# A change to a kernel

A Trainium2 kernel in Tile. Each change is traced through the code before it is run; then its result is given, and at the end why.

## The inputs

From the reference program:

~~~python
kernel_name = 'mk_xattn_ffn_d4_seqx_r8_e91ff7'
~~~

The reference program's inputs, by name, type and shape:

~~~text
x: float32 [128, 64, 128]
ctx_1024: float32 [128, 64, 128]
mask_Bx1xSxS2_if1: int32 [128, 1, 64, 64]
mask_Bx1x1xS2_bk0: bool [128, 1, 1, 64]
mask_Bx1xSxS2_ik1: int32 [128, 1, 64, 64]
mask_BxSxS2_ik1: int32 [128, 64, 64]
L0_xattn_W_q: float32 [128, 128]
L0_xattn_b_q: float32 [128]
L0_xattn_W_k: float32 [128, 128]
L0_xattn_b_k: float32 [128]
L0_xattn_W_v: float32 [128, 128]
L0_xattn_b_v: float32 [128]
L0_xattn_W_o: float32 [128, 128]
L0_xattn_b_o: float32 [128]
L0_ffn_gate_w: float32 [128, 8]
L0_ffn_gate_b: float32 [8]
L0_ffn_expert_w: float32 [8, 128, 128]
L0_ffn_expert_b: float32 [8, 128]
L1_xattn_Wq: float32 [128, 128]
L1_xattn_Wk: float32 [128, 128]
L1_xattn_Wv: float32 [128, 128]
L1_xattn_Wo: float32 [128, 128]
L1_xattn_rel_bias: float32 [16, 32]
L1_ffn_gate_w: float32 [2, 128]
L1_ffn_w1: float32 [2, 128, 512]
L1_ffn_b1: float32 [2, 512]
L1_ffn_w2: float32 [2, 512, 128]
L1_ffn_b2: float32 [2, 128]
L1_ffn_sw1: float32 [128, 512]
L1_ffn_sb1: float32 [512]
L1_ffn_sw2: float32 [512, 128]
L1_ffn_sb2: float32 [128]
L2_xattn_Wq: float32 [128, 128]
L2_xattn_bq: float32 [128]
L2_xattn_Wk: float32 [128, 128]
L2_xattn_bk: float32 [128]
L2_xattn_Wv: float32 [128, 128]
L2_xattn_bv: float32 [128]
L2_xattn_Wo: float32 [128, 128]
L2_xattn_bo: float32 [128]
L2_ffn_router_w: float32 [7, 128]
L2_ffn_routing_bias: float32 [7]
L2_ffn_sw1: float32 [352, 128]
L2_ffn_sw2: float32 [128, 352]
L2_ffn_sw3: float32 [352, 128]
L2_ffn_ew1: float32 [7, 352, 128]
L2_ffn_ew2: float32 [7, 128, 352]
L2_ffn_ew3: float32 [7, 352, 128]
L3_xattn_gamma: float32 [128]
L3_xattn_beta: float32 [128]
L3_ffn_Wq: float32 [4, 128, 128]
L3_ffn_bq: float32 [4, 128]
L3_ffn_Wk: float32 [4, 128, 128]
L3_ffn_bk: float32 [4, 128]
L3_ffn_Wv: float32 [4, 128, 128]
L3_ffn_bv: float32 [4, 128]
L3_ffn_Wg1: float32 [128, 128]
L3_ffn_bg1: float32 [128]
L3_ffn_Wg2: float32 [128, 4]
L3_ffn_bg2: float32 [4]
L3_ffn_Wo: float32 [128, 128]
L3_ffn_bo: float32 [128]
~~~

## The kernel

This version passes the check below. Parts that the changes do not touch are left out, as marked.

~~~python
import math
from contextlib import ExitStack
import numpy as np
import concourse.bass as bass
import concourse.tile as tile
from concourse import mybir
from concourse.masks import make_identity
from concourse._compat import with_exitstack
F32 = mybir.dt.float32
I32 = mybir.dt.int32
U8 = mybir.dt.uint8
BF16 = mybir.dt.bfloat16
AF = mybir.ActivationFunctionType
ALU = mybir.AluOpType
AX = mybir.AxisListType
PSUM = bass.MemoryType.PSUM
P = 128
S = 64
D = 128
H = 16
DK = 8
NB = 128
NPAIR = NB // 2
TP = 4
NG = NPAIR // TP
GB = 2 * TP
GT = GB * S
VC = 96
EPS = 1e-5
NEG = -float(2**100)
# ... lines 31 to 33 left out
R_LEN = 1171
C_BQ0, C_BK0, C_BV0, C_BQ2, C_BK2, C_BG1, C_B1, C_LEN = 0, 1, 2, 3, 4, 5, 6, 18
M_L0, M_L1, M_L2, M_E0, M_L3, M_LEN = 0, 4, 8, 12, 20, 34
FW = 3072
# ... lines 38 to 50 stand in the diff
        self.slot = None
        self.uses = 0
        self.end = 0.0
        self.full, self.parts, self.readers = [], [], []
class Op:
    def __init__(self, durs, fn, pri, lat, mode, port):
        self.durs, self.fn, self.pri, self.lat, self.mode, self.port = durs, fn, pri, lat, mode, port
        self.eng = next(iter(durs)) if len(durs) == 1 else None
        self.deps, self.succ, self.res = set(), [], []
    def emit(self):
        return self.fn() if len(self.durs) == 1 else self.fn(self.eng)
class Plan:
# ... lines 63 to 74 stand in the diff
            deps.update(x.full)
            deps.update(x.parts)
        for x in w:
            deps.update(x.full)
            deps.update(x.parts)
            deps.update(x.readers)
        for x in p:
            deps.update(x.full)
            deps.update(x.readers)
        for x in r:
            x.readers.append(o)
        for x in w:
            x.full, x.parts, x.readers = [o], [], []
        for x in p:
            x.parts.append(o)
        deps.discard(o)
        for x in {id(x): x for x in (*r, *w, *p, *hold)}.values():
            if x.tag is not None:
                x.uses += 1
                o.res.append(x)
        self.ops.append(o)
        return o
    def order(self):
        ready = [[] for _ in range(5)]
        free = [0.0] * 5
        mode = None
# ... lines 101 to 111 left out
        while len(done) < len(self.ops):
            best = None
            for e in range(5):
                cands, lo = [], None
                for o in ready[e]:
# ... lines 117 to 136 left out
                            break
                        t = max(t, f[n - 1])
                    if t is None:
                        continue
# ... lines 141 to 147 stand in the diff
            assert best is not None, "no op can start"
            _, t, e, o = best
            for n in o.durs:
                ready[n].remove(o)
# ... lines 152 to 157 left out
            o.eng = e
            free[e] = t + o.durs[e]
            if e == PE:
                mode = o.mode
# ... lines 162 to 177 left out
def kernel_body(ctx: ExitStack, tc: tile.TileContext, a: dict, out: bass.AP):
    nc = tc.nc
    V, A, G, T, SY = nc.vector, nc.scalar, nc.gpsimd, nc.tensor, nc.sync
    const = ctx.enter_context(tc.tile_pool(name="const", bufs=1))
    psum = ctx.enter_context(tc.tile_pool(name="psum", bufs=1, space=PSUM))
    def bc(ap, axis, shape):
        return ap.unsqueeze(axis).to_broadcast(shape)
    def sb(name, shape, dt=F32):
        return const.tile(shape, dt, name=name)
    ident = sb("ident", [P, P])
    ones = sb("ones", [P, P])
    cst = sb("cst", [P, 8])
    cols = sb("cols", [P, C_LEN])
    rows = sb("rows", [P, R_LEN])
    mats = sb("mats", [P, M_L3, P])
    expb = sb("expb", [8, D])
# ... lines 194 to 233 stand in the diff
    vaugs = [sb(f"vaug{i}", [P, 2 * GB * VC + 8]) for i in range(2)]
    counts = {t: n for t, (n, _) in spec.items()}
    kinds["h"] = [hbig[:, i, :] for i in range(NH)]
    kinds["h3"], kinds["hx"] = kinds["h"][:6], kinds["h"][6:]
    kinds["h2"] = [hbig[:, i, :] for i in range(NH // 2, NH)]
    hflat = hbig.rearrange("p n c -> p (n c)")
    kinds["wt"] = [hflat[:, i * EW : (i + 1) * EW] for i in range(3)]
# ... lines 241 to 243 left out
    kinds["b"] = [psum.tile([P, GT], F32, name=f"b{i}") for i in range(4)]
    kinds["S"] = [psum.tile([P, 4, GT], F32, name="S")]
    kinds["kv"] = [None, None]
    kinds["turn"] = [None]
    for t in ("h", "h2", "h3", "hx", "wt", "gg", "mw", "b", "S", "kv", "turn"):
        counts[t] = len(kinds[t])
    plan = Plan(counts, 2)
    op = plan.op
    def tl(r):
        return kinds[r.tag][r.slot]
    def g4(ap):
        return ap.rearrange("p (t d) -> p t d", t=TP)
    def tok_major(ap, g, i):
        return ap[g * GB : (g + 1) * GB].rearrange("(t i) q k -> i q t k", i=2)[i]
    X = [Res() for _ in range(NG)]
# ... lines 259 to 266 stand in the diff
            SY.dma_start(out=d, in_=s_)
        return op(SP, 0.68 * n, fn, r=r, w=w, p=p, pri=pri, lat=lat, **kw)
    def mats_in(lo, hi):
        return a["mats"][lo:hi].rearrange("n p d -> p n d")
    def setup():
        make_identity(nc, ident)
# ... lines 273 to 278 stand in the diff
            G.memset(oaug[64:128, n + 8 : n + 16], 1.0)
    C = W["cst"]
    op(POOL, 2.0, setup, p=[C], pri=-9)
    for i in range(2):
        op(POOL, 2.0, lambda i=i: G.memset(kbds[i], 0.0), w=[KB[i]], pri=-8)
        op(DVE, 1.0, lambda i=i: V.memset(vaugs[i], 0.0), w=[VA[i]], pri=-8)
    dma(cst, a["cst"], p=[C], pri=-9)
    dma(cols, a["cols"], p=[C], pri=-9)
    dma(mats[:, M_L0:M_L1], mats_in(M_L0, M_L1), w=[W["m0"]], pri=-9, lat=4)
# ... lines 288 to 291 left out
    op(DVE, 0.3, scale_bq, r=[C], p=[W["bq"]], pri=-9)
# ... lines 293 to 298 left out
    dma(rows, a["rows"].partition_broadcast(P), w=[W["rows"]], pri=-1, lat=4)
    dma(mats[:, M_E0:M_L3], mats_in(M_E0, M_L3), w=[W["e0"]], pri=1, lat=5)
    dma(expb, a["expert_b"], p=[W["e0"]], pri=1)
    dma(gws, a["gws"], p=[W["misc"]], pri=1)
    dma(mats[:, M_L1:M_L2], mats_in(M_L1, M_L2), w=[W["m1"]], pri=9, lat=4)
    dma(fw[:, 0:1536], a["l1_w1"], p=[W["fw"]], pri=16, lat=6)
    dma(
        fw[:, 1536:3072].rearrange("p (c d) -> p c d", d=D),
        a["l1_w2"].rearrange("(c p) d -> p c d", p=P), p=[W["fw"]], pri=16, lat=6,
    )
# ... lines 309 to 317 stand in the diff
    op(DVE, 0.6, b2_row, w=[W["rows"]], pri=-4)
    pbv = Res("b")
    op(
        PE, 0.25,
        lambda: T.matmul(
            tl(pbv)[:, 0:D], lhsT=cols[:, C_BV0 : C_BV0 + 1].to_broadcast([P, P]), rhs=mats[:, M_L0 + 3, :],
            start=True, stop=True,
        ),
        r=[C, W["m0"]], w=[pbv], pri=-5, mode="f",
# ... lines 327 to 344 left out
        op(PE, 4.0, rel_mm, r=[relr, rbr], w=[pb], pri=40, mode="s")
# ... lines 346 to 353 left out
    def stats(g, pri, src=None, dst=None, R=None, M=None):
# ... lines 355 to 357 left out
        def fn():
            s_ = tl(st).rearrange("p (t k) -> p t k", t=TP)
            for t in range(TP):
                V.bn_stats(s_[:, t, :], y()[:, t, :])
            for t in range(TP):
                V.bn_aggr(m[:, g, t, :], s_[:, t, :])
        op(DVE, 1.15, fn, r=[X[g] if R is None else R, st], w=[MV[g] if M is None else M], pri=pri)
    def pow_rs(g, pri, m, dst, M, R):
        def fn():
            G.tensor_scalar(ve[:, g, :], m[:, g, :, 1], EPS, None, ALU.add)
            G.tensor_tensor(dst[:, g, :], ve[:, g, :], mhalf.to_broadcast([P, TP]), ALU.pow)
            if dst is rstd:
                G.tensor_scalar(ve[:, g, :], m[:, g, :, 0], -1.0, None, ALU.mult)
                G.tensor_tensor(nmr[:, g, :], ve[:, g, :], rstd[:, g, :], ALU.mult)
        op(POOL, 1.8 if dst is rstd else 1.3, fn, r=[M, C], w=[R], pri=pri)
    def ln_stats(g, pri):
        pow_rs(g, pri, mv, rstd, MV[g], RS[g])
    def ln_xn(g, pri, after=(), hold=(), tag="xn"):
        xn = Res(tag)
        def fn(e):
            y = g4(tl(xn))
            for t in range(TP):
                n = slice(t, t + 1)
                if e == ACT:
                    A.activation(
                        y[:, t, :], xg[g][:, t, :], AF.Identity, bias=nmr[:, g, n], scale=rstd[:, g, n]
                    )
                else:
                    V.tensor_scalar(
                        y[:, t, :], xg[g][:, t, :], mv[:, g, t, 0:1], rstd[:, g, n], ALU.subtract, ALU.mult
                    )
        op(
            ACT, 1.6, fn, r=[X[g], RS[g], MV[g]], w=[xn], hold=hold, pri=pri, after=after, alt=[(DVE, 1.3)], port=True
        )
        return xn
    def transpose4(src, dst, pri):
        b = Res("b")
        def fn():
            y = g4(tl(src))
            for t in range(TP):
                T.transpose(tl(b)[:, t * P : (t + 1) * P], y[:, t, :], ident)
        op(PE, 0.46, fn, r=[src, C], w=[b], hold=[dst], pri=pri, mode="f")
        return b
    def copy_out(b, dst, pri, scale=None):
        def fn(e):
            if e == DVE:
                V.tensor_scalar(tl(dst), tl(b), 1.0 if scale is None else scale, None, ALU.mult)
            elif scale is None:
                A.copy(tl(dst), tl(b))
            else:
                A.activation(tl(dst), tl(b), AF.Copy, scale=scale)
        op(ACT, 0.6, fn, r=[b], w=[dst], pri=pri, alt=[(DVE, 0.7)])
    def layer_norm(g, pri, tag, scale=None, after=(), hold=()):
        ln_stats(g, pri)
        xn = ln_xn(g, pri, after, hold)
        xnT = Res(tag)
# ... lines 414 to 428 left out
    def proj(w, wr, src, dst, pri, bias_=None, scale=1.0, extra=()):
# ... lines 430 to 434 left out
        def fn(e):
            if e == DVE:
                V.tensor_scalar(tl(dst), tl(b), scale, 0.0 if bias_ is None else bias_, ALU.mult, ALU.add)
            elif bias_ is None:
                A.activation(tl(dst), tl(b), AF.Copy, scale=scale)
            else:
                A.activation(tl(dst), tl(b), AF.Identity, bias=bias_, scale=scale)
        op(ACT, 0.69, fn, r=[b, W["bq"]], w=[dst], pri=pri, alt=[(DVE, 0.75)])
    def fill_kbd(k, kv, kb, pri):
        def fn():
            kbd = kbds[kv.slot]
            for t in range(4):
                SY.dma_start(
                    out=kbd.rearrange("(n t) e c -> t n e c", t=4)[t][:, t, :],
                    in_=tl(k).rearrange("(n t) c -> t n c", t=4)[t],
                )
        op(SP, 2.7, fn, r=[k, *KB], w=[kb], hold=[kv], pri=pri, lat=2.2)
# ... lines 452 to 454 left out
    def vproj(srcs, ws, wr, kv, va, pri, extra=()):
        b = Res("b")
        n = len(srcs)
        def fn():
            for bb in range(GB):
                for e in range(n):
                    for par in range(2):
                        T.matmul(
                            tl(b)[64 * par : 64 * par + 64, bb * 64 : bb * 64 + 64],
                            lhsT=tl(srcs[e])[:, bb * 64 : bb * 64 + 64],
                            rhs=ws[e][:, par * 64 : par * 64 + 64],
                            start=(e == 0),
                            stop=(e == n - 1),
                        )
# ... lines 469 to 476 left out
    def vproj_by_batch(src, w, wr, kv, va, pri, bias_off, extra=()):
        b = Res("b")
        def fn():
            for n in range(TP):
                for i in range(2):
                    bb = 2 * n + i
                    T.matmul(
                        tl(b)[64 * i : 64 * i + 64, n * P : (n + 1) * P],
                        lhsT=tl(src)[:, bb * 64 : bb * 64 + 64], rhs=w, start=True, stop=True,
                    )
        op(PE, 0.9, fn, r=[src, wr, *extra], w=[b], hold=[kv], pri=pri, mode="c")
# ... lines 488 to 500 left out
        op(DVE, 1.5, evac, r=[b, W["rows"], *VA], w=[va], hold=[kv], pri=pri)
    def scores(q, kv, kb, v, pri, keymask=None):
        sc = Res("S")
        def fn():
            ps, qT, kbd = tl(sc), tl(q), kbds[kv.slot]
            if keymask is not None:
                km = tl(keymask).bitcast(BF16).rearrange("p (b k) -> p b k", k=S)
                for i in range(2):
                    for r in range(4):
                        row = slice(32 * r, 32 * r + 1)
                        T.matmul(
                            ps[64 * i : 64 * i + 64, r, :],
                            lhsT=ones_bf[row, :],
                            rhs=bc(km[row, 4 * v + i : 4 * v + i + 3 : 2, :], 2, [1, 2, 4, S]),
                            start=True,
                            stop=False,
                        )
            for u in range(2):
                for i in range(2):
                    b = 4 * v + 2 * u + i
                    for r in range(4):
                        row = slice(32 * r, 32 * r + 32)
                        T.matmul(
                            ps[64 * i : 64 * i + 64, r, u * 256 : u * 256 + 256],
                            lhsT=qT[row, 64 * b : 64 * b + 64],
                            rhs=kbd[row, :, 64 * b : 64 * b + 64],
                            start=keymask is None,
                            stop=keymask is None or u == 1,
                        )
        extra = [] if keymask is None else [keymask, C]
        op(PE, 0.92 if keymask is None else 1.17, fn, r=[q, kb, *extra], w=[sc], hold=[kv], pri=pri, mode="s")
# ... lines 532 to 536 left out
    def maximum(s, pri, src=None):
        mxr = Res("mx")
        R = s if src is None else src
        def fn():
            y = tl(R) if src is None else tl(R).rearrange("p r c -> p (r c)")
            V.tensor_reduce(tl(mxr), heads(y), AX.X, ALU.max)
        op(DVE, 2.22, fn, r=[R], w=[mxr], pri=pri)
# ... lines 544 to 548 left out
        def fn():
            for c in range(4):
                h = slice(c * n, c * n + n)
                y = heads(tl(s))[:, h, :]
                G.tensor_tensor(y, y, bc(tl(mxr)[:, h], 2, [P, n, S]), ALU.subtract)
        op(POOL, 3.9, fn, r=[mxr], w=[s], pri=pri)
    def attend(s, kv, va, v, pri):
        po = Res("b", acc=True)
        for u in range(2):
            ps = []
            for p in range(2):
                b, pT = Res("b"), Res("p")
                def tr(u=u, p=p, b=b):
# ... lines 562 to 592 left out
        def fn():
            V.reciprocal(tl(ri), tl(po)[:, 256:512])
            V.tensor_tensor(tl(oT)[:, 256 * v : 256 * v + 256], tl(po)[:, 0:256], tl(ri), ALU.mult)
        op(DVE, 2.15, fn, r=[po, ri], p=[oT], pri=pri)
    def product(s, kv, va, v, oT, pri):
        po = (Res("b"), Res("b"))
        def fn():
            for u in range(2):
                for t in range(4):
                    for r in range(4):
                        for i in range(2):
                            w0 = ((2 * v + u) * 4 + r) * VC + 8 * ((0, 5, 8, 1)[t] + i)
                            c = ((2 * r + u) * 4 + t) * S
                            row = slice(64 * i, 64 * i + 64)
                            T.matmul(
                                tl(po[i])[32 * r : 32 * r + 32, u * S : (u + 1) * S],
                                lhsT=vaugs[kv.slot][row, w0 : w0 + 32],
                                rhs=tl(s)[row, c : c + S],
                                start=(t == 0),
                                stop=(t == 3),
                            )
        op(PE, 1.3, fn, r=[s, va], w=po, hold=[kv, oT], pri=pri, mode="w")
# ... lines 615 to 621 left out
    def out_proj(g, oT, wo, wr, pri, last=False):
        py = Res("b")
        def fn():
            for t in range(TP):
                T.matmul(
                    tl(py)[:, t * P : (t + 1) * P], lhsT=tl(oT)[:, t * P : (t + 1) * P], rhs=wo, start=True, stop=True
                )
        op(PE, 0.89, fn, r=[oT, wr], w=[py], pri=pri, mode="f")
# ... lines 630 to 640 left out
    mark = {}
    def attention(g, layer, pri):
        gate = mark.get((g, layer), mark.get("ahead", ()))
        c = load_ctxT(g, pri, gate)
        kv = Res("kv")
        kb, va = Res(), Res()
        W_ = W[f"m{layer}"]
        m0 = (M_L0, M_L1, M_L2)[layer]
# ... lines 649 to 657 left out
        _, xnT = layer_norm(g, pri, "xnT", after=(*c.full, *m.full, *m.parts), hold=[kv])
# ... lines 659 to 679 left out
        bq = None if layer == 1 else bqs[:, n : n + 1]
# ... lines 681 to 690 left out
        for v in range(2):
# ... lines 692 to 705 left out
            elif layer == 1:
                op(
                    DVE, 2.3,
                    lambda sc=sc, s=s: V.tensor_tensor(
# ... lines 710 to 736 left out
    def l0f(g, pri):
        _, xnT = layer_norm(g, pri, "fx")
        mark[(g, 1)] = (plan.ops[-1],)
        pg, gt = Res("b"), Res("gt")
        def gate():
# ... lines 742 to 746 left out
        op(PE, 0.9, gate, r=[xnT, W["misc"]], w=[pg], hold=[gt], pri=pri, mode="f")
        full = [P, TP, 8]
        def parts():
# ... lines 750 to 772 left out
        op(DVE, 0.6, g1, r=[W["rows"]], w=[gt, pg], pri=pri)
        op(ACT, 0.23, lambda: A.activation(raw(), raw(), AF.Exp), w=[pg], pri=pri)
        op(DVE, 1.65, g2, w=[gt, pg], pri=pri)
        pw, wT = Res("b"), Res("fm")
        def tr():
# ... lines 778 to 780 left out
        op(PE, 0.46, tr, r=[gt, C], w=[pw], hold=[wT], pri=pri, mode="f")
# ... lines 782 to 789 left out
        op(PE, 1.0, eb, r=[wT, W["e0"]], w=[pb], pri=pri, mode="f")
# ... lines 791 to 811 left out
    def l1f(g, pri):
        xn, xnT = layer_norm(g, pri, "fx")
        mark[(g, 2)] = (plan.ops[-1],)
        add_row(g, R_B20, pri)
        pg, gt = Res("b"), Res("gt")
        def gate():
# ... lines 818 to 822 left out
        op(PE, 0.9, gate, r=[xnT, W["misc"]], w=[pg], hold=[gt], pri=pri, mode="f")
# ... lines 824 to 829 left out
        op(DVE, 0.35, choose, r=[pg], w=[gt], pri=pri)
# ... lines 831 to 846 left out
        for idx, n in enumerate((8, 9, 10, 11, 4, 5, 6, 7, 0, 1, 2, 3)):
            src = (m0T, m1T, xnT)[n // 4]
# ... lines 849 to 864 left out
        py = Res("b", acc=True)
        for t in range(TP):
            def down(t=t):
                for n in range(12):
                    T.matmul(
                        tl(py)[:, t * P : (t + 1) * P], lhsT=tl(hs[n])[:, t * P : (t + 1) * P], rhs=w2f[:, n, :],
                        start=(n == 0), stop=(n == 11),
                    )
            op(PE, 2.76, down, r=[*hs.values(), W["fw"]], p=[py], pri=pri, mode="f")
        mark.setdefault("l1f", []).append(plan.ops[-1])
# ... lines 875 to 880 stand in the diff
            for t in range(TP):
                T.matmul(
# ... lines 883 to 989 stand in the diff
        for c in range(3):
            n = min(P, HID - c * P)
            pa, pc, sl, h = Res("b"), Res("b"), Res("fm"), Res("h2")
            hs.append(h)
            for ps, off in ((pa, 0), (pc, HID)):
                op(
                    PE, 0.855 * nt / 4,
                    lambda ps=ps, off=off, c=c, n=n: T.matmul(
                        tl(ps)[0:n, 0:m], lhsT=w()[:, off + c * P : off + c * P + n], rhs=tl(xT)[:, 0:m],
# ... lines 999 to 1014 left out
        py = Res("b", acc=True)
        for t in range(nt):
            def down(t=t):
                w2 = w()[:, 2 * HID : EW].rearrange("p (c d) -> p c d", d=D)
                for c in range(3):
                    n = min(P, HID - c * P)
                    T.matmul(
                        tl(py)[:, t * P : (t + 1) * P], lhsT=tl(hs[c])[0:n, t * P : (t + 1) * P],
                        rhs=w2[0:n, c, :], start=(c == 0), stop=(c == 2),
                    )
# ... lines 1025 to 1034 stand in the diff
                V.scalar_tensor_tensor(
# ... lines 1036 to 1065 stand in the diff
        yg = Res("k")
        for t in range(TP):
            n = TP * g + t
            op(
# ... lines 1070 to 1086 stand in the diff
        cv = Res("fx")
        for i in range(2):
            for n in range(2):
                b0 = g * GB + 4 * n + 2 * i
                dma(
# ... lines 1092 to 1095 left out
                    p=[cv], pri=pri, lat=3.0, after=mark["gate3"],
                )
        c = load_ctxT(g, pri, mark["gate3"])
        _, xnT = layer_norm(g, pri, "xnT", scale=1.0 / math.sqrt(D))
# ... lines 1100 to 1110 left out
        op(PE, 0.6, sc, r=[xnT, c], w=[b], hold=[s], pri=pri, mode="c")
        full = [P, TP, S]
# ... lines 1113 to 1127 left out
        def sums():
            V.tensor_reduce(tl(sm)[:, 0:TP], g4(tl(s)), AX.X, ALU.add)
            V.reciprocal(tl(sm)[:, 0:TP], tl(sm)[:, 0:TP])
        op(DVE, 0.6, sums, r=[s], w=[sm], pri=pri)
        pt, pT = Res("b"), Res("p")
        def tr():
            for n in range(2):
                T.transpose(tl(pt)[:, n * P : (n + 1) * P], tl(s)[:, n * P : (n + 1) * P], ident)
        op(PE, 0.23, tr, r=[s, C], w=[pt], hold=[pT], pri=pri, mode="f")
        op(ACT, 0.37, lambda: A.copy(tl(pT)[:, 0:256], tl(pt)[:, 0:256]), r=[pt], w=[pT], pri=pri)
        pos_, y = (Res("b"), Res("b")), Res("o")
# ... lines 1139 to 1150 left out
        op(PE, 1.0, av, r=[pT, cv], w=pos_, hold=[y], pri=pri, mode="v")
# ... lines 1152 to 1161 left out
        stats(g, pri, src=lambda: g4(tl(y)), dst=mv3, R=y, M=M3)
# ... lines 1163 to 1169 left out
        op(DVE, 1.3, norm, r=[R3, M3], w=[y], pri=pri)
# ... lines 1171 to 1180 left out
    def mix(gs, pri):
        nb = GB * len(gs)
        after = (*mark["gate3"], *mark.get("mixed", ()))
        xnTs, pooled = [], Res("gg")
        for n, g in enumerate(gs):
            _, xnT = layer_norm(g, pri, "h3", after=after)
# ... lines 1187 to 1232 left out
        op(DVE, 2.3, choose, r=[pg, W["rows"], C], w=[sel], pri=pri)
        op(ACT, 0.2, lambda: A.activation(cells()[1][3], cells()[1][3], AF.Exp), w=[sel], pri=pri)
        def weigh():
# ... lines 1236 to 1241 left out
            dg = tl(pooled)[0:nb, 64 : 64 + 4 * nb].rearrange("p (e b) -> p e b", e=4)
            for e in range(4):
                V.tensor_scalar(dg[:, e, :], ident[0:nb, 0:nb], wm[:, e : e + 1], None, ALU.mult)
        op(DVE, 1.5, weigh, r=[C], w=[sel, pooled], pri=pri)
# ... lines 1246 to 1257 left out
        op(PE, 0.4, b3mm, r=[pooled, W["misc2"]], w=[pb], pri=pri, mode="f")
# ... lines 1259 to 1265 left out
        mixw = Res("mw")
# ... lines 1267 to 1270 left out
        op(DVE, 0.7, put, r=[pb, pd], w=[mixw], pri=pri)
        mark["mixed"] = mixw.full
        return xnTs, mixw, nb
    def l3f(g, n, xnT, mixw, nb, pri):
        def b3T(i):
            return tl(mixw)[:, i * nb + GB * n : i * nb + GB * n + GB]
# ... lines 1277 to 1279 left out
        kv = Res("kv")
        kb, va = Res(), Res()
        for e in range(4):
            xe = Res("hx")
            op(
                POOL, 1.1,
                lambda e=e, xe=xe: G.tensor_tensor(
# ... lines 1287 to 1293 stand in the diff
        for i, (dst, w0) in enumerate(((q, q0), (k, k0))):
            b = Res("b", acc=True)
            for e in range(4):
                op(
                    PE, 0.86,
                    lambda e=e, w0=w0, b=b: T.matmul(
                        tl(b), lhsT=l3m[:, w0 + e, :], rhs=tl(xs[e]), start=(e == 0), stop=(e == 3)
                    ),
                    r=[xs[e], W["l3"]], p=[b], hold=[dst], pri=pri, mode="f",
# ... lines 1303 to 1314 left out
        for v in range(2):
            sc = scores(q, kv, kb, v, pri)
            s = Res("s")
            if v == 0:
                mxr = maximum(s, pri, src=sc)
                op(
                    DVE, 2.4,
                    lambda sc=sc, s=s, mxr=mxr: V.tensor_tensor(
# ... lines 1323 to 1335 left out
            po = attend(s, kv, va, v, pri)
            normalise(po, oT, v, pri)
        def b_v(e):
            y = tl(oT).rearrange("p (b q) -> p b q", q=S)
            (G if e == POOL else V).tensor_tensor(y, y, bc(b3T(2), 2, v3_), ALU.add)
        op(POOL, 1.2, b_v, r=[mixw], w=[oT], pri=pri, alt=[(DVE, 0.7)], port=True)
# ... lines 1342 to 1354 stand in the diff
                attention(g, part, pri)
    dma(
        fw[:, 0 : 14 * P].rearrange("p (n d) -> p n d", d=P), mats_in(M_L3, M_LEN), w=[W["fw"], W["l3"]],
# ... lines 1358 to 1379 stand in the diff
            o.emit()
def _relative_one_hot():
    hot = np.zeros((32, 127), np.float32)
    bounds = [8, 12, 16, 23, 32, 46]
# ... lines 1384 to 1389 left out
def _constants():
    return np.tile(np.arange(8, 0, -1, dtype=np.float32), (P, 1))
# ... lines 1392 to 1397 left out
def _layouts(i):
# ... lines 1399 to 1418 left out
    d["cols"] = np.stack(
# ... lines 1420 to 1422 left out
        axis=1,
# ... lines 1424 to 1429 left out
    d["gws"] = np.concatenate(
        [i["L0_ffn_gate_w"], i["L1_ffn_gate_w"].T, i["L2_ffn_router_w"].T, i["L3_ffn_Wg2"]], axis=1
    )
    d["b3"] = np.stack([_by_dim(i["L3_ffn_bq"]), _by_dim(i["L3_ffn_bk"]), i["L3_ffn_bv"]])
    d["expert_b"] = i["L0_ffn_expert_b"]
    d["l1_w1"] = np.concatenate([*i["L1_ffn_w1"], i["L1_ffn_sw1"]], axis=1)
    d["l1_w2"] = np.concatenate([*i["L1_ffn_w2"], i["L1_ffn_sw2"]], axis=0)
    w2 = np.zeros((E2 + 1, 3 * P, D), np.float32)
    w2[:, :HID] = np.stack([*i["L2_ffn_ew2"], i["L2_ffn_sw2"]]).transpose(0, 2, 1)
    w1 = np.stack([*i["L2_ffn_ew1"], i["L2_ffn_sw1"]]).transpose(0, 2, 1)
    w3 = np.stack([*i["L2_ffn_ew3"], i["L2_ffn_sw3"]]).transpose(0, 2, 1)
    w2 = w2.reshape(E2 + 1, 3, P, D).transpose(0, 2, 1, 3).reshape(E2 + 1, P, 3 * D)
# ... lines 1442 to 1448 stand in the diff
    import concourse.bacc as _bacc
    from concourse.bass_utils import run_bass_kernel_spmd as _run
    arrays = _layouts({k: np.asarray(v) for k, v in inputs.items()})
    nc = _bacc.Bacc("TRN2", target_bir_lowering=False, num_devices=1)
# ... lines 1453 to 1458 left out
    out = nc.dram_tensor("out_0", (NB, S, D), F32, kind="ExternalOutput").ap()
# ... lines 1460 to 1463 left out
~~~

## The check

Each version is built for the chip and then run in the instruction-level simulator with its race detector on. The run must end, and the outputs must be finite and agree with the reference within bounds. A version can fail by a data race, a semaphore race, a deadlock, NaN or inf, wrong values, a read of memory that it has not written, or a refusal by the build. The simulator fills memory that was never written with NaN and refuses most reads of bytes that still belong to an earlier tile. Tile gives a tile its slot at its first write; tiles of one tag take their slots in the order in which the code first writes them, while other ready work may be reordered; a deadlock over slots is found when the kernel is built.

## Change 1, to the kernel above

~~~diff
--- before.py
+++ after.py
@@ -38,13 +38,23 @@
 NH = 14
 E2, HID = 7, 352
 EW = 2 * HID + 3 * D
-BN = 3
+BN = 2
 BT = BN * P
 NBLK = (NB * S + E2 * (BT - 1)) // BT
 NTHR = -(-NB * S // BT)
+CAP = NB * S + BT
+FILL = 11
+S_THR, S_J, S_BASE, S_E = 0, NTHR, NTHR + NBLK, NTHR + NBLK + E2
+S_LEN = S_E + E2
+ROUTE = "p"
+ROUND = (0, 4, 8, 12, 14, 15)
+SPREAD = 8.0
+EARLY, PRI_SH, PRI_LATE = 9, 1500, 4001
 GATE = 4
-SKEW, SKEW3, ALT = 15.0, 12.0, 0.5
+SKEW, SKEW3, ALT, WINDOW = 15.0, 12.0, 0.5, 0.2
 PE, ACT, DVE, POOL, SP = range(5)
+PRI = {
+}
 class Res:
     def __init__(self, tag=None, acc=False):
         self.tag, self.acc = tag, acc
@@ -63,12 +73,17 @@
     LAT = {PE: 0.30, ACT: 0.20, DVE: 0.15, POOL: 0.20, SP: 2.3}
     def __init__(self, slots, acc_max):
         self.ops = []
+        self.stage = ""
         self.slots = slots
         self.acc_max = acc_max
     def op(
         self, eng, dur, fn, r=(), w=(), p=(), hold=(), pri=0, lat=None, mode=None, after=(), alt=(), port=False
     ):
+        path = fn.__qualname__.split("locals>.")
+        name = f"{self.stage} {path[1].strip('.<>')} {path[-1]} {eng}"
+        pri += PRI.get(name, 0.0)
         o = Op({eng: dur, **dict(alt)}, fn, (pri, len(self.ops)), lat, mode, port)
+        o.name = name
         deps = o.deps
         deps.update(after)
         for x in r:
@@ -141,7 +156,7 @@
                     cands.append((t, o))
                     lo = t if lo is None else min(lo, t)
                 if cands:
-                    pick = min((o.pri, t, o) for t, o in cands if t <= lo + 0.2)
+                    pick = min((o.pri, t, o) for t, o in cands if t <= lo + WINDOW)
                     key = pick[1] + (pick[2].durs[e] if len(pick[2].durs) > 1 else 0.0) * ALT
                     if best is None or key < best[0]:
                         best = (key, pick[1], e, pick[2])
@@ -194,40 +209,40 @@
     gws = sb("gws", [P, 21])
     b3 = sb("b3", [4, 3, D])
     tri = sb("tri", [P, P])
-    srt = sb("srt", [P, NTHR + NBLK + 1])
+    srt = sb("srt", [P, S_LEN])
     ones_bf = sb("ones_bf", [P, S], BF16)
     mhalf = sb("mhalf", [P, 1])
     bqs = sb("bqs", [P, 2])
     scrap = sb("scrap", [P, 1])
     bias = sb("bias", [P, H * S])
     oaug = sb("oaug", [P, 48])
-    lg = sb("lg", [P, NPAIR, E2])
+    run = sb("run", [P, E2])
     mv = sb("mv", [P, NG, TP, 2])
     rstd = sb("rstd", [P, NG, TP])
     nmr = sb("nmr", [P, NG, TP])
     ve = sb("ve", [P, NG, TP])
     mv3 = sb("mv3", [P, NG, TP, 2])
     rs3 = sb("rs3", [P, NG, TP])
-    tok = sb("tok", [P, 4, NPAIR])
-    pos = sb("pos", [P, NPAIR], I32)
-    wrow = sb("wrow", [P, NBLK], I32)
-    small = sb("small", [P, 3 * NBLK])
+    tok = sb("tok", [P, 3, NPAIR])
+    ypos = sb("ypos", [P, NPAIR], I32)
+    tab = sb("tab", [1, 2 * NBLK], I32)
     xg = [sb(f"x{g}", [P, TP, D]) for g in range(NG)]
     fw = sb("fw", [P, FW])
     hbig = sb("hbig", [P, NH, GT])
-    xs_d = tc.dram_tile([NBLK * BT, D], F32, name="xs_d")
+    xs_d = tc.dram_tile([E2 * CAP, D], F32, name="xs_d")
     ys_d = tc.dram_tile([NBLK * BT, D], F32, name="ys_d")
     desc = cst
-    mx, tw, wsh, posf = (tok[:, n, :] for n in range(4))
+    mxs, wsh, posf = (tok[:, n, :] for n in range(3))
     gate0, gate1, router, wg2 = gws[:, 0:8], gws[:, 8:10], gws[:, 10:17], gws[:, 17:21]
     fw2 = fw[:, 14 * P : 14 * P + EW]
     l3m = fw[:, 0 : 14 * P].rearrange("p (n d) -> p n d", d=P)
     w2f = fw[:, 1536:3072].rearrange("p (c d) -> p c d", d=D)
     spec = {
-        "c": (3, [P, GT]), "q": (3, [P, GT]), "k": (2, [P, GT]), "o": (2, [P, GT]),
+        "c": (2, [P, GT]), "q": (3, [P, GT]), "k": (2, [P, GT]), "o": (2, [P, GT]),
         "xnT": (1, [P, GT]), "xn": (2, [P, GT]), "fx": (3, [P, GT]), "fm": (3, [P, GT]), "p": (4, [P, GT]),
         "s": (3, [P, 2048]), "m": (2, [P, 256]), "mb": (3, [P, 256]), "mx": (3, [P, 32]), "ri": (2, [P, 256]),
         "st": (4, [P, TP * 6]), "gt": (2, [P, 72]),
+        "rt": (2, [P, 400]),
     }
     kinds = {t: [sb(f"{t}{i}", shape) for i in range(n)] for t, (n, shape) in spec.items()}
     kbds = [sb(f"kbd{i}", [P, 4, GT]) for i in range(2)]
@@ -259,8 +274,9 @@
     MV = [Res() for _ in range(NG)]
     RS = [Res() for _ in range(NG)]
     KB, VA = [Res(), Res()], [Res(), Res()]
-    W = {n: Res() for n in ("cst", "m0", "m1", "m2", "e0", "rows", "fw", "fw2", "misc", "misc2", "bq", "l3", "bias", "lg")}
-    XS, YS, SORT = Res(), Res(), Res()
+    W = {n: Res() for n in ("cst", "m0", "m1", "m2", "e0", "rows", "fw", "fw2", "misc", "misc2", "bq", "l3", "bias")}
+    XS, YS, RUN, POS, YPOS, TAB = (Res() for _ in range(6))
+    WSH = [Res() for _ in range(NG)]
     def dma(dst, src, r=(), w=(), p=(), pri=0, n=1, lat=None, **kw):
         def fn():
             d, s_ = (dst() if callable(dst) else dst), (src() if callable(src) else src)
@@ -273,6 +289,7 @@
         G.memset(ones, 1.0)
         G.memset(ones_bf, 1.0)
         G.memset(mhalf, -0.5)
+        G.memset(run, 0.0)
         G.memset(oaug, 0.0)
         for n in (0, 32):
             G.memset(oaug[0:64, n : n + 8], 1.0)
@@ -309,9 +326,11 @@
     dma(mats[:, M_L2:M_E0], mats_in(M_L2, M_E0), w=[W["m2"]], pri=30, lat=4)
     for dst, src in ((b3, a["b3"].rearrange("n e d -> e n d")), (tri, a["tri"]), (srt, a["srt"])):
         dma(dst, src, p=[W["misc2"]], pri=40)
-    x_rows = a["x"].rearrange("b q d -> (b q) d")
-    dma(xs_d[0 : NB * S], x_rows, w=[XS], pri=60, lat=20)
-    dma(xs_d[NB * S :], x_rows[0 : NBLK * BT - NB * S], w=[XS], pri=60, lat=20)
+    for n in range(E2 * CAP // (FILL * P)):
+        dma(
+            xs_d[n * FILL * P : (n + 1) * FILL * P].rearrange("(p k) d -> p k d", p=P),
+            bc(ones, 1, [P, FILL, D]), r=[C], p=[XS], pri=14 + n, lat=6,
+        )
     def b2_row():
         V.tensor_tensor(rows[:, R_B20 : R_B20 + D], rows[:, R_B20 : R_B20 + D], rows[:, R_B21 : R_B21 + D], ALU.add)
         V.tensor_tensor(rows[:, R_B20 : R_B20 + D], rows[:, R_B20 : R_B20 + D], rows[:, R_SB2 : R_SB2 + D], ALU.add)
@@ -875,6 +894,17 @@
         op(DVE, 0.69, lambda: V.tensor_tensor(xg[g], xg[g], g4(tl(py)), ALU.add), r=[py], w=[X[g]], pri=pri)
         stats(g, pri)
     def route(g, pri):
+        g0 = max(n for n in ROUND if n <= g)
+        m = min([n for n in (*ROUND, NG) if n > g]) - g0
+        if g == g0:
+            mark["rt"] = Res("rt")
+        rt = mark["rt"]
+        nt, n = m * TP, m * TP * E2
+        full = [P, nt, E2]
+        def part(i):
+            return tl(rt)[:, i * n : i * n + n].rearrange("p (t e) -> p t e", e=E2)
+        def col(i):
+            return tl(rt)[:, 3 * n + nt * i : 3 * n + nt * i + nt]
         _, xnT = layer_norm(g, pri, "fx")
         pr = Res("b")
         def fn():
@@ -883,107 +913,135 @@
                     tl(pr)[:, 8 * t : 8 * t + E2], lhsT=tl(xnT)[:, t * P : (t + 1) * P], rhs=router,
                     start=True, stop=True,
                 )
-        op(PE, 0.9, fn, r=[xnT, W["misc"]], w=[pr], pri=pri, mode="f")
+        op(PE, 0.9, fn, r=[xnT, W["misc"]], w=[pr], hold=[rt], pri=pri, mode="f")
+        at = (g - g0) * TP
         op(
             DVE, 0.2,
             lambda: V.tensor_tensor(
-                lg[:, TP * g : TP * g + TP, :],
+                part(0)[:, at : at + TP, :],
                 tl(pr)[:, 0 : 8 * TP].rearrange("p (t e) -> p t e", e=8)[:, :, 0:E2],
                 bc(rows[:, R_RB : R_RB + E2], 1, [P, TP, E2]), ALU.add,
             ),
-            r=[pr, W["rows"]], p=[W["lg"]], pri=pri,
-        )
-    def sort(pri):
-        full = [P, NPAIR, E2]
-        gate = mark["l1f"]
-        L = W["lg"]
-        oh, su0, su1, rank, misc = (Res("h2") for _ in range(5))
-        TOK = SORT
-        def v3(r, n=NPAIR):
-            return tl(r)[:, 0 : n * E2].rearrange("p (n e) -> p n e", e=E2)
-        mark["routed"] = list(L.parts)
-        op(DVE, 0.35, lambda: V.tensor_scalar(lg, lg, -50.0, 50.0, ALU.max, ALU.min), w=[L], pri=pri)
-        op(ACT, 1.9, lambda: A.activation(lg, lg, AF.Exp, scale=-1.0), w=[L], pri=pri)
-        def s1():
-            V.tensor_scalar(lg, lg, 1.0, None, ALU.add)
-            V.reciprocal(lg, lg)
-            V.tensor_reduce(mx, lg, AX.X, ALU.max)
-            V.tensor_tensor(v3(oh), lg, bc(mx, 2, full), ALU.is_equal)
-            V.tensor_tensor(v3(oh), v3(oh), bc(desc[:, 0:E2], 1, full), ALU.mult)
-            V.tensor_reduce(tw, v3(oh), AX.X, ALU.max)
-            V.tensor_tensor(v3(oh), v3(oh), bc(tw, 2, full), ALU.is_equal)
-        op(DVE, 6.5, s1, r=[L, C], w=[oh, TOK], pri=pri, after=gate)
-        pre, tot = Res("b"), Res("b")
-        for ps, m in ((tot, ones), (pre, tri)):
-            op(
-                PE, 0.86,
-                lambda ps=ps, m=m: T.matmul(
-                    tl(ps)[:, 0 : NPAIR * E2], lhsT=m, rhs=tl(oh)[:, 0 : NPAIR * E2], start=True, stop=True
-                ),
-                r=[oh, W["misc2"], C], w=[ps], pri=pri, mode="f",
-            )
-        def s2():
-            s_ = [tl(r)[:, 0 : (NPAIR + 1) * E2].rearrange("p (n e) -> p n e", e=E2) for r in (su0, su1)]
-            V.memset(s_[0][:, 0:1, :], 0.0)
-            V.memset(s_[1][:, 0:1, :], 0.0)
-            V.tensor_copy(s_[0][:, 1:, :], tl(tot)[:, 0 : NPAIR * E2].rearrange("p (n e) -> p n e", e=E2))
-            step, src = 1, 0
-            while step < NPAIR:
-                f, to = s_[src], s_[1 - src]
-                V.tensor_copy(to[:, 1 : 1 + step, :], f[:, 1 : 1 + step, :])
-                V.tensor_tensor(to[:, 1 + step :, :], f[:, 1 + step :, :], f[:, 1 : NPAIR + 1 - step, :], ALU.add)
-                step, src = 2 * step, 1 - src
-            sums = s_[src]
-            cnt = sums[:, NPAIR, :]
-            cmp = tl(misc)[:, 0 : E2 * NTHR].rearrange("p (e n) -> p e n", e=E2)
-            nb, ends = small[:, 0:E2], small[:, 16 : 16 + E2]
-            V.tensor_tensor(cmp, bc(cnt, 2, [P, E2, NTHR]), bc(srt[:, 0:NTHR], 1, [P, E2, NTHR]), ALU.is_gt)
-            V.tensor_reduce(nb, cmp, AX.X, ALU.add)
-            V.tensor_copy(ends[:, 0:1], nb[:, 0:1])
-            for e in range(1, E2):
-                V.tensor_tensor(ends[:, e : e + 1], ends[:, e - 1 : e], nb[:, e : e + 1], ALU.add)
-            V.tensor_tensor(nb, ends, nb, ALU.subtract)
-            V.tensor_scalar(nb, nb, float(BT), None, ALU.mult)
+            r=[pr, W["rows"]], p=[rt], pri=pri,
+        )
+        if g < g0 + m - 1:
+            return
+        op(DVE, 0.2, lambda: V.tensor_scalar(part(0), part(0), -50.0, 50.0, ALU.max, ALU.min), w=[rt], pri=pri)
+        op(
+            ACT, 0.2 + 0.1 * m, lambda: A.activation(tl(rt)[:, 0:n], tl(rt)[:, 0:n], AF.Exp, scale=-1.0), w=[rt],
+            pri=pri,
+        )
+        def r2():
+            w, oh, mx, key = part(0), part(1), col(0), col(1)
+            V.tensor_scalar(w, w, 1.0, None, ALU.add)
+            V.reciprocal(w, w)
+            V.tensor_reduce(mx, w, AX.X, ALU.max)
+            V.tensor_tensor(oh, w, bc(mx, 2, full), ALU.is_equal)
+            V.tensor_tensor(oh, oh, bc(desc[:, 0:E2], 1, full), ALU.mult)
+            V.tensor_reduce(key, oh, AX.X, ALU.max)
+            V.tensor_tensor(oh, oh, bc(key, 2, full), ALU.is_equal)
+        op(DVE, 1.1 + 0.3 * m, r2, r=[C], w=[rt], pri=pri)
+        def r3():
+            oh, sums = part(1), part(2)
+            G.tensor_scalar(sums[:, 0, :], run, 1.0, None, ALU.mult)
+            for t in range(nt):
+                G.tensor_tensor(sums[:, t + 1, :] if t < nt - 1 else run, sums[:, t, :], oh[:, t, :], ALU.add)
+        op(POOL, 0.3 + 0.8 * m, r3, w=[rt, RUN], pri=pri - 1)
+        rank = Res("b")
+        def count():
+            for w, i, k in ((tri, 1, True), (ones, 2, False)):
+                T.matmul(tl(rank)[:, 0:n], lhsT=w, rhs=tl(rt)[:, i * n : i * n + n], start=k, stop=not k)
+        op(PE, 0.3 + 0.1 * m, count, r=[rt, W["misc2"], C], w=[rank], pri=pri - 1, mode="f")
+        cs = slice(TP * g0, TP * g0 + nt)
+        def r4():
+            w, oh = part(0), part(1)
             V.tensor_tensor(
-                v3(rank), tl(pre)[:, 0 : NPAIR * E2].rearrange("p (n e) -> p n e", e=E2), sums[:, 0:NPAIR, :], ALU.add
-            )
-            V.tensor_tensor(v3(rank), v3(rank), bc(nb, 1, full), ALU.add)
-            V.tensor_tensor(v3(rank), v3(rank), v3(oh), ALU.mult)
-            V.tensor_reduce(posf, v3(rank), AX.X, ALU.add)
-            V.tensor_copy(pos, posf)
-        POS, WR = mark["POS"], mark["WR"]
-        op(DVE, 11.0, s2, r=[oh, tot, pre, W["misc2"]], w=[su0, su1, rank, misc, TOK, POS], pri=pri, after=gate)
-        def s3():
-            own = tl(misc)[:, 0 : NBLK * E2].rearrange("p (n e) -> p n e", e=E2)
-            ends, of = small[:, 16 : 16 + E2], small[:, 32 : 32 + NBLK]
-            V.tensor_tensor(
-                own, bc(ends, 1, [P, NBLK, E2]), bc(srt[:, NTHR : NTHR + NBLK], 2, [P, NBLK, E2]), ALU.is_le
-            )
-            V.tensor_reduce(of, own, AX.X, ALU.add)
-            V.tensor_scalar(of, of, float(E2 - 1), float(P), ALU.min, ALU.mult)
-            V.tensor_scalar(wrow, of, srt[:, NTHR + NBLK : NTHR + NBLK + 1], None, ALU.add)
-        op(DVE, 1.2, s3, r=[W["misc2"]], w=[misc, TOK, WR], pri=pri)
-        def s4_():
+                w, tl(rank)[:, 0:n].rearrange("p (t e) -> p t e", e=E2),
+                bc(srt[:, S_BASE : S_BASE + E2], 1, full), ALU.add,
+            )
+            V.tensor_tensor(w, w, oh, ALU.mult)
+            V.tensor_reduce(posf[:, cs], w, AX.X, ALU.add)
+            V.tensor_copy(col(3).bitcast(I32), posf[:, cs])
+        op(DVE, 0.5 + 0.3 * m, r4, r=[rank, W["misc2"]], w=[rt], p=[POS], pri=pri - 1)
+        def r5():
+            mx, tw = col(0), col(1)
             V.tensor_scalar(mx, mx, 1e-8, float(np.float32(1.0 - 1e-8)), ALU.max, ALU.min)
             V.tensor_scalar(tw, mx, 0.5, 1e-8, ALU.add, ALU.add)
             V.tensor_scalar(tw, tw, 0.5, 2.0, ALU.max, ALU.min)
             V.reciprocal(tw, tw)
-            V.tensor_scalar(wsh, tw, 0.5, None, ALU.mult)
-            V.tensor_tensor(mx, mx, tw, ALU.mult)
-        op(DVE, 1.4, s4_, w=[TOK, mark["WSH"]], pri=pri)
-    def scatter(g, pri):
-        xn = ln_xn(g, pri, mark["POS"].full, tag="p")
-        def fn(t):
-            n = TP * g + t
+            V.tensor_scalar(wsh[:, cs], tw, 0.5, None, ALU.mult)
+            V.tensor_tensor(mxs[:, cs], mx, tw, ALU.mult)
+        op(DVE, 0.8, r5, w=[rt, *WSH[g0 : g0 + m]], pri=pri)
+        def scatter(xn, k, t):
             w = G.indirect_dma_start(
-                out=xs_d, out_offset=bass.IndirectOffsetOnAxis(ap=pos[:, n : n + 1], axis=0),
+                out=xs_d, out_offset=bass.IndirectOffsetOnAxis(ap=col(3).bitcast(I32)[:, k + t : k + t + 1], axis=0),
                 in_=g4(tl(xn))[:, t, :], in_offset=None,
             )
             tc.declare_no_dep(w.ins, group="scatter", reason="rows of other tokens")
             tc.add_to_no_dep_group("scatter", w.ins)
             G.memset(scrap, 0.0)
-        for t in range(TP):
-            op(POOL, 1.3, lambda t=t: fn(t), r=[xn, mark["POS"]], p=[XS], pri=pri, lat=2.3)
+        fill = [o for o in XS.parts if o not in mark["scatter"]]
+        pos_ = list(POS.parts)
+        for k in range(m):
+            q = pri + (SPREAD * k if m > 2 else -8)
+            xn = ln_xn(g0 + k, q, after=pos_, tag=ROUTE)
+            for t in range(TP):
+                o = op(
+                    POOL, 1.3, lambda t=t, k=k, xn=xn: scatter(xn, TP * k, t), r=[xn, rt], p=[XS], pri=q, lat=2.3,
+                    after=fill,
+                )
+                mark["scatter"].add(o)
+    def table(pri):
+        tot, t0, t1 = Res("b"), Res("p"), Res("p")
+        op(
+            PE, 0.25, lambda: T.matmul(tl(tot)[:, 0:E2], lhsT=ones, rhs=run, start=True, stop=True),
+            r=[RUN, C], w=[tot], hold=[t0, t1], pri=pri, mode="f",
+        )
+        def seven(i):
+            return tl(t1)[:, 400 + 8 * i : 400 + 8 * i + E2]
+        cnt, nb, ends, bb, base, dg = (lambda i=i: seven(i) for i in range(6))
+        ebase = srt[:, S_BASE : S_BASE + E2]
+        def b1():
+            V.tensor_copy(cnt(), tl(tot)[:, 0:E2])
+            y = tl(t0)[:, 0 : E2 * NTHR].rearrange("p (e n) -> p e n", e=E2)
+            full = [P, E2, NTHR]
+            V.tensor_tensor(y, bc(cnt(), 2, full), bc(srt[:, S_THR : S_THR + NTHR], 1, full), ALU.is_gt)
+            V.tensor_reduce(nb(), y, AX.X, ALU.add)
+            V.tensor_copy(ends()[:, 0:1], nb()[:, 0:1])
+            for e in range(1, E2):
+                V.tensor_tensor(ends()[:, e : e + 1], ends()[:, e - 1 : e], nb()[:, e : e + 1], ALU.add)
+            V.tensor_tensor(bb(), ends(), nb(), ALU.subtract)
+            V.scalar_tensor_tensor(base(), bb(), -float(BT), ebase, ALU.mult, ALU.add)
+            full = [P, NBLK, E2]
+            own, tmp = (
+                tl(r)[:, 0 : NBLK * E2].rearrange("p (j e) -> p j e", e=E2) for r in (t0, t1)
+            )
+            js = bc(srt[:, S_J : S_J + NBLK], 2, full)
+            V.tensor_tensor(own, bc(bb(), 1, full), js, ALU.is_le)
+            V.tensor_tensor(tmp, bc(ends(), 1, full), js, ALU.is_le)
+            V.tensor_tensor(own, own, tmp, ALU.subtract)
+            V.tensor_tensor(tmp, own, bc(srt[:, S_E : S_E + E2], 1, full), ALU.mult)
+            of = tl(t0)[:, 400 : 400 + NBLK]
+            V.tensor_reduce(of, tmp, AX.X, ALU.add)
+            V.tensor_copy(tab[:, NBLK : 2 * NBLK], of[0:1])
+            V.scalar_tensor_tensor(tmp, js, float(BT), bc(base(), 1, full), ALU.mult, ALU.add)
+            V.tensor_tensor(tmp, tmp, own, ALU.mult)
+            V.tensor_reduce(of, tmp, AX.X, ALU.add)
+            V.tensor_copy(tab[:, 0:NBLK], of[0:1])
+        op(DVE, 6.0, b1, r=[tot, W["misc2"]], w=[t0, t1, TAB], pri=pri)
+        def b2():
+            V.tensor_scalar(nb(), base(), -1.0, None, ALU.mult)
+            V.tensor_copy(dg()[:, 0:1], nb()[:, 0:1])
+            V.tensor_tensor(dg()[:, 1:E2], nb()[:, 1:E2], nb()[:, 0 : E2 - 1], ALU.subtract)
+            full = [P, NPAIR, E2]
+            y = tl(t0)[:, 0 : NPAIR * E2].rearrange("p (n e) -> p n e", e=E2)
+            z = tl(t1)[:, 0:NPAIR]
+            V.tensor_tensor(y, bc(posf, 2, full), bc(ebase, 1, full), ALU.is_ge)
+            V.tensor_tensor(y, y, bc(dg(), 1, full), ALU.mult)
+            V.tensor_reduce(z, y, AX.X, ALU.add)
+            V.tensor_tensor(z, z, posf, ALU.add)
+            V.tensor_copy(ypos, z)
+        op(DVE, 3.0, b2, r=[POS, W["misc2"]], w=[t0, t1, YPOS], pri=pri + 500)
     def swiglu(xT, nt, w, wr, pri, after=()):
         m = nt * P
         hs = []
@@ -1025,10 +1083,10 @@
             op(PE, 0.69, down, r=[*hs, wr], p=[py], pri=pri, mode="f")
         return py
     def shared(g, pri):
-        xn = ln_xn(g, pri, mark["routed"])
-        xnT = Res("fx")
+        xn = ln_xn(g, pri, mark["l1f"])
+        xnT = Res("p")
         copy_out(transpose4(xn, xnT, pri), xnT, pri)
-        py = swiglu(xnT, TP, lambda: fw2, W["fw2"], pri, after=mark["l1f"] + mark["routed"])
+        py = swiglu(xnT, TP, lambda: fw2, W["fw2"], pri, after=mark["l1f"])
         def fn():
             for t in range(TP):
                 n = TP * g + t
@@ -1036,30 +1094,40 @@
                     xg[g][:, t, :], tl(py)[:, t * P : (t + 1) * P], wsh[:, n : n + 1], xg[g][:, t, :],
                     ALU.mult, ALU.add,
                 )
-        mark.setdefault("sh", []).append(op(DVE, 1.4, fn, r=[py, mark["WSH"]], w=[X[g]], pri=pri))
+        mark.setdefault("sh", []).append(op(DVE, 1.4, fn, r=[py, WSH[g]], w=[X[g]], pri=pri))
     def block(j, pri):
         wt, xb, xbT = Res("wt"), Res("q"), Res("fx")
-        op(
-            POOL, 1.0,
-            lambda: G.indirect_dma_start(
-                out=tl(wt), out_offset=None, in_=a["l2_w"],
-                in_offset=bass.IndirectOffsetOnAxis(ap=wrow[:, j : j + 1], axis=0),
-            ),
-            r=[mark["WR"]], w=[wt], pri=pri - 1, lat=5, after=mark["l1f"],
+        def load(dst, src, col, top):
+            at = nc.values_load(
+                tab[0:1, col : col + 1], engines=[mybir.EngineType.SP], min_val=0, max_val=top,
+                skip_runtime_bounds_check_because="made from counts of tokens",
+            )
+            SY.dma_start(out=dst(), in_=src(at))
+        op(
+            SP, 1.5,
+            lambda: load(lambda: tl(wt), lambda at: a["l2_w"][bass.ds(at, P), :], NBLK + j, (E2 - 1) * P),
+            r=[TAB], w=[wt], pri=pri - 1, lat=5, after=mark["l1f"],
         )
         rows_j = slice(j * BT, (j + 1) * BT)
         def view(r):
             return tl(r)[:, 0:BT].rearrange("p (t d) -> p t d", d=D)
-        dma(lambda: view(xb), xs_d[rows_j].rearrange("(t p) d -> p t d", p=P), r=[XS], w=[xb], pri=pri - 1)
+        op(
+            SP, 1.5,
+            lambda: load(
+                lambda: view(xb), lambda at: xs_d[bass.ds(at, BT), :].rearrange("(t p) d -> p t d", p=P),
+                j, E2 * CAP - BT,
+            ),
+            r=[TAB, XS], w=[xb], hold=[wt], pri=pri - 1, lat=3,
+        )
         b = Res("b")
         def tr():
             for t in range(BN):
                 T.transpose(tl(b)[:, t * P : (t + 1) * P], view(xb)[:, t, :], ident)
-        op(PE, 0.33, tr, r=[xb, C], w=[b], hold=[xbT], pri=pri, mode="f")
-        op(ACT, 0.47, lambda: A.copy(tl(xbT)[:, 0:BT], tl(b)[:, 0:BT]), r=[b], w=[xbT], pri=pri)
+        op(PE, 0.115 * BN, tr, r=[xb, C], w=[b], hold=[xbT], pri=pri, mode="f")
+        op(ACT, 0.14 + 0.11 * BN, lambda: A.copy(tl(xbT)[:, 0:BT], tl(b)[:, 0:BT]), r=[b], w=[xbT], pri=pri)
         py = swiglu(xbT, BN, lambda: tl(wt), wt, pri)
         yb = Res("o")
-        o = op(ACT, 0.47, lambda: A.copy(tl(yb)[:, 0:BT], tl(py)[:, 0:BT]), r=[py], w=[yb], pri=pri)
+        o = op(ACT, 0.14 + 0.11 * BN, lambda: A.copy(tl(yb)[:, 0:BT], tl(py)[:, 0:BT]), r=[py], w=[yb], pri=pri)
         mark.setdefault("blk", []).append(o)
         dma(ys_d[rows_j].rearrange("(t p) d -> p t d", p=P), lambda: view(yb), r=[yb], p=[YS], pri=pri)
     def gather(g, pri):
@@ -1070,17 +1138,17 @@
                 POOL, 1.0,
                 lambda t=t, n=n: G.indirect_dma_start(
                     out=g4(tl(yg))[:, t, :], out_offset=None, in_=ys_d,
-                    in_offset=bass.IndirectOffsetOnAxis(ap=pos[:, n : n + 1], axis=0),
+                    in_offset=bass.IndirectOffsetOnAxis(ap=ypos[:, n : n + 1], axis=0),
                 ),
-                r=[YS, mark["POS"]], p=[yg], pri=pri, lat=2.6,
+                r=[YS, YPOS], p=[yg], pri=pri, lat=2.6,
             )
         def fn():
             for t in range(TP):
                 n = TP * g + t
                 V.scalar_tensor_tensor(
-                    xg[g][:, t, :], g4(tl(yg))[:, t, :], mx[:, n : n + 1], xg[g][:, t, :], ALU.mult, ALU.add
-                )
-        op(DVE, 1.4, fn, r=[yg, mark["WSH"]], w=[X[g]], pri=pri)
+                    xg[g][:, t, :], g4(tl(yg))[:, t, :], mxs[:, n : n + 1], xg[g][:, t, :], ALU.mult, ALU.add
+                )
+        op(DVE, 1.4, fn, r=[yg, WSH[g]], w=[X[g]], pri=pri)
         stats(g, pri)
     def l3x(g, pri):
         m = load_mask("m_bss", g, pri, mark["gate3"])
@@ -1287,7 +1355,7 @@
                     tl(xe).rearrange("p (b q) -> p b q", q=S), tl(xnT).rearrange("p (b q) -> p b q", q=S),
                     bc(wbc(e), 2, v3_), ALU.mult,
                 ),
-                r=[xnT, mixw], w=[xe], hold=[kv], pri=pri,
+                r=[xnT, mixw], w=[xe], hold=[kv], pri=pri, after=mark["hx"],
             )
             xs.append(xe)
         q, k = Res("q"), Res("k")
@@ -1342,13 +1410,13 @@
         out_proj(g, oT, l3m[:, 1, :], W["l3"], pri, last=True)
         for i in range(2):
             dma(tok_major(out, g, i), xg[g][64 * i : 64 * i + 64], r=[X[g]], pri=pri)
-    for n in ("POS", "WR", "WSH"):
-        mark[n] = Res()
+    mark["scatter"] = set()
     for g in range(NG):
         base = 10.0 * g
         stats(g, base - 0.5)
         for layer, part in enumerate((0, l0f, 1, l1f, 2, route)):
             pri = base + SKEW * layer
+            plan.stage = part.__name__ if callable(part) else f"x{part}"
             if callable(part):
                 part(g, pri)
             else:
@@ -1358,22 +1426,32 @@
         pri=500, lat=8, after=mark["l1f"],
     )
     dma(fw2, a["l2_w"][E2 * P : (E2 + 1) * P], w=[W["fw2"]], pri=499, lat=6, after=mark["l1f"])
-    sort(1000)
+    plan.stage = "table"
+    table(1000)
+    for g in range(EARLY):
+        plan.stage = "shared"
+        shared(g, PRI_SH + g)
+    for j in range(NBLK):
+        plan.stage = "block"
+        block(j, 2000 + 2 * j)
+    mark["l1f"].append(mark["blk"][-3])
+    for g in range(EARLY, NG):
+        plan.stage = "shared"
+        shared(g, PRI_LATE + 10 * g)
+    mark["gate3"] = tuple(mark["blk"])
+    mark["hx"] = tuple(mark["sh"])
     for g in range(NG):
-        scatter(g, 1001)
-    for g in range(NG):
-        shared(g, 3000 + g)
-    for j in range(NBLK):
-        block(j, 2000 + 2 * j)
-    mark["gate3"] = tuple(mark["sh"]) + tuple(mark["blk"])
-    for g in range(NG):
+        plan.stage = "gather"
         gather(g, 4000 + 10 * g)
     for c in range(0, NG, GATE):
         gs = range(c, c + GATE)
         for g in gs:
+            plan.stage = "l3x"
             l3x(g, 4000 + 10 * g)
+        plan.stage = "mix"
         xnTs, mixw, nb = mix(gs, 4000 + 10 * c)
         for n, g in enumerate(gs):
+            plan.stage = "l3f"
             l3f(g, n, xnTs[n], mixw, nb, 4000 + 10 * g + SKEW3)
     with tc.manual_schedule():
         for o in plan.order():
@@ -1442,7 +1520,8 @@
     d["l2_w"] = np.concatenate([w1, w3, w2], axis=2).reshape((E2 + 1) * P, EW)
     d["tri"] = np.triu(np.ones((P, P), np.float32), 1)
     d["srt"] = np.concatenate(
-        [np.tile(np.arange(NTHR) * BT, (P, 1)), np.tile(np.arange(NBLK), (P, 1)), np.arange(P)[:, None]], axis=1
+        [np.tile(v, (P, 1)) for v in (np.arange(NTHR) * BT, np.arange(NBLK), np.arange(E2) * CAP, np.arange(E2) * P)],
+        axis=1,
     ).astype(np.float32)
     return {k: np.ascontiguousarray(v) for k, v in d.items()}
 def kernel(**inputs):
~~~

### Trace

1. Hunks in order.
- Constants: BN 3→2, so BT=256. Adds CAP, FILL, the S_* columns, ROUND and PRI.
- `op`: a name is made from `fn.__qualname__`. The pick window becomes a constant.
- Tiles: `srt` widens, `run`, `ypos`, `tab` and tag "rt" (2 slots of 400) arrive, "c" goes from 3 slots to 2, and `lg`, `pos`, `wrow`, `small` leave. `xs_d` grows to E2*CAP rows.
- Resources: RUN, POS, YPOS, TAB, WSH[g] replace SORT and the marks. `run` is memset in setup.
- `xs_d` is filled with ones instead of x rows.
- `route` now does ranking and scatter in rounds. `sort` becomes `table`.
- `shared`: xnT takes tag "p", and gating is by l1f.
- `block`: register-addressed SP loads replace the indirect weight load.
- `gather`: uses `ypos` and `mxs`.
- `l3f`: `after=mark["hx"]`. The main loop is reordered and `gate3` is blocks only.
- Host: new `srt` contents.

2. Constants. NB*S=8192. NBLK=(8192+7*255)//256=9977//256=38. NTHR=32. CAP=8448 and E2*CAP=59136. FILL*P=1408 and 59136/1408=42 exactly, so the fill loop leaves no row unwritten. `srt` columns are 0..31, 32..69, 70..76 and 77..83, width 84. The host concatenates 32+38+7+7=84, which agrees.

3. Names. Every op function shown is nested in the kernel function, so splitting on "locals>." gives at least two parts and `path[1]` exists. `PRI` is empty, so priorities do not move. Omitted callers are not visible.

4. Space. Old `srt` was 22+28+1=51 columns. Changes in bytes per partition: lg -1792, srt +132, run +28, tok -256, pos -256, wrow -112, small -336, ypos +256, tab +304, c -2048, rt +3200. The net is -880, so the layout shrinks.

5. "rt" columns. In a round of m groups, n=28m, three parts use 84m, and `col(3)` ends at 84m+16m=100m. ROUND gives m=4,4,4,2,1,1, so the maximum is exactly 400. For g=15, g0=15 and `min([NG])-15`=1, which is right. `part`, `col` and `n` are identical for all groups of one round, so logits written by early groups land where the last group reads them.

6. Ranking. Does the running count double or miss a tile? `sums[:,0]` is `run`. Then sums[t+1]=sums[t]+oh[t], and at t=nt-1 the target is `run`. With m=1, sums 0..3 are written and `run` takes the fourth sum. `count` issues tri with start=True, stop=False, then ones with start=False, stop=True, over the same n≤112 columns of one bank. Tri is strict upper, so it counts lower partitions, and ones @ sums counts earlier tiles. Ranks are unique per expert. `run` is zeroed in setup under C. r3 does not name C, but it follows r2 through `rt`, and r2 has `r=[C]`.

7. Positions. r4 adds e*CAP, masks by oh, sums to `posf[:,cs]` and copies as int32 into `col(3)`. The largest value is 6*8448+8191=58879, below 59136 and exact in fp32. r5 overwrites only cols 0 and 1, so `col(3)` survives until the scatters, which read `rt`. The scatter index is TP*k+t within nt, and `xn`, `k`, `t` are bound as defaults.

8. Can a fill land on a scattered row? Each scatter has `after=fill`, with fill taken from XS.parts minus `mark["scatter"]`, so it holds all 42 fills and the emission order is fill first. The tile tracker then sees a write after a write on `xs_d` and supplies the completion wait. Scatters are exempt only among their own group, and all issue from the one Pool queue, behind the first one that waits. Closed as far as printed.

9. Does the repeated LN in the scatter use the right x? `ln_xn(g0+k)` registers as a reader of X, RS and MV before `shared` or `gather` register writes. Correct values.

10. `table`. cnt = ones @ run. nb counts thresholds 256n<cnt, which is ceil(cnt/256), up to 32. Own = (bb<=j)-(ends<=j), one-hot for used blocks. Start = 256j + e*CAP - 256bb. For the last expert with 8192 tokens, j=31 gives 50688+7936=58624, below the declared top 58880. For unused j, own is zero, the start is 0 and expert 0's weights load, so reads stay in filled rows. `of` sits at t0 400..437, clear of own's 266 columns. `seven` runs to column 447 of t1, clear of tmp's 266. `tab` is [1,76] and both halves are written.

11. b2: dg(0)=-base0 and dg(e)=base(e-1)-base(e), so the sum over e*CAP<=pos telescopes to -base(e). ypos = pos - e*CAP + 256*bb, at most 38*256-1. y's 448 columns overwrite `of` in t0, but b1 has already copied it to `tab`. z uses t1 0..63 and base sits at 432. Sound.

12. Block loads. `values_load` reads `tab` on SP, with r=[TAB]. The weight slice is P rows at e*128, top 768, and the destination is [128,1088]. Rows are viewed as [128,2,128], matching `view`. One Python value is consumed at once by its DMA, so register lifetimes are short. Whether the builder takes these arguments is not decided by the printed lines.

13. Memory under `hbig`. "wt" covers columns 0..3263 (h slots 0..6), "h2" slots 7..13, "h3" slots 0..5, "hx" slots 6..13. Does dropping `sh` from gate3 let layer 3 clobber h2? h3 touches only wt bytes, gated by every block. hx touches h2 and the end of wt. It waits on `mark["hx"]`, all shared ops, and on mixw, which follows gate3. Covered. The lines giving "gg" and "mw" their memory are left out.

14. Slots. Can rt deadlock? Round k frees its slot after its scatters, which need "p" and earlier work only. `table` holds two of four "p" slots and waits only on routes. Late shared waits on `blk[-3]`, which waits on no late shared. No cycle is seen.

15. Padding rows are ones, so block results there are finite and never gathered. `wsh` and `mxs` carry WSH[g], read by shared and gather. b1, b2 and r4 read PSUM through at most one operand each.

16. Weighing: nothing printed fails. The riskiest new access is the register-addressed read of `xs_d`, closed by `r=[TAB, XS]` and the count-derived bound of 58624 under 58880. The residual risk is build handling of register loads and unseen homes of "gg" and "mw". The forecast is a pass.

Verdict before the run: it passes the check (chance of passing: 82 in 100).

### Result

The version passed the check.

## Why change 1 passed

A near version read memory that it had not written, or went out of bounds:

~~~text
RuntimeError: Attempt to read data for sbuf tensor rt0_151 (id: 92) accessed memory that's partially uninitialized
~~~

From that version to this one:

~~~diff
--- before.py
+++ after.py
@@ -915,9 +915,9 @@
                 )
         op(PE, 0.9, fn, r=[xnT, W["misc"]], w=[pr], hold=[rt], pri=pri, mode="f")
-        k = (g - g0) * TP
+        at = (g - g0) * TP
         op(
             DVE, 0.2,
             lambda: V.tensor_tensor(
-                part(0)[:, k : k + TP, :],
+                part(0)[:, at : at + TP, :],
                 tl(pr)[:, 0 : 8 * TP].rearrange("p (t e) -> p t e", e=8)[:, :, 0:E2],
                 bc(rows[:, R_RB : R_RB + E2], 1, [P, TP, E2]), ALU.add,
~~~

`route` only records lambdas. They run later, at `o.emit()`, so each reads its call's variables as they stand at the end of that call. The easiest place to break is the logits write, `part(0)[:, at : at + TP, :]`. It has no default binding, unlike `lambda t=t, k=k, xn=xn`. It is right because `at = (g - g0) * TP` is never rebound in the call.

In the near version the offset was `k`, and the same call later runs `for k in range(m)`. Only the last group of a round gets past `if g < g0 + m - 1:` and reaches that loop. With m=4 its `k` ends at 3 instead of 12, so it writes tiles 3 to 6 and leaves 12 to 15 unwritten. With m=2, `k` is 1 instead of 4, leaving 5 to 7 unwritten. With m=1 it is 0 either way.

The next op, the clamp `V.tensor_scalar(part(0), part(0), -50.0, 50.0, ALU.max, ALU.min)`, reads all of `part(0)`. It is the likely reader behind "rt0_151 ... partially uninitialized", since the message names the tile but not the instruction. The deciding rule, Python's late binding of closures, comes from the code.

The trace in hindsight. The outcome was right, but no step tested the point the near version broke. Step 5 came closest: it checked that "`part`, `col` and `n` are identical for all groups of one round", yet did not ask what value `at` has at emission. Step 7 noticed that "`xn`, `k`, `t` are bound as defaults" for the scatter only.

One small slip, in step 10: `seven` "runs to column 447"; `seven(5)` covers 440 to 446. It still clears `tmp`'s 266 columns.

Step 12 left the builder's handling of `values_load` open, and step 13 left the homes of "gg" and "mw" open because those lines are left out. The pass settles both for the check, not for the chip. Step 14 found no slot cycle, and the pass agrees.

To carry over. When recorded lambdas are emitted after the enclosing call has ended, check every unbound variable they read for a later rebinding in that call, such as a loop reusing the name, and work out the slice with its final value.
